# A change to a kernel

A Trainium2 kernel in raw Bass. Each change is traced through the code before it is run; then its result is given, and at the end why.

## The inputs

From the reference program:

~~~python
kernel_name = 'mk_lm_tower_d1_tok_ids256_r4_ca94a4'
~~~

The reference program's inputs, by name, type and shape:

~~~text
x: int32 [2, 1024]
L0_tok_embedding: float32 [32000, 64]
L0_tok_gates: float32 [32000]
L0_attn_ln_g: float32 [64]
L0_attn_ln_b: float32 [64]
L0_attn_w1: float32 [64, 64]
L0_attn_b1: float32 [64]
L0_attn_w2: float32 [64, 64]
L0_attn_b2: float32 [64]
L0_attn_w3: float32 [64, 64]
L0_attn_b3: float32 [64]
L0_attn_down_w: float32 [64, 128]
L0_attn_down_b: float32 [64]
L0_attn_hconv_w: float32 [64, 64, 3]
L0_attn_hconv_b: float32 [64]
L0_attn_f_inproj: float32 [2, 256, 64]
L0_attn_f_convw: float32 [2, 128, 4]
L0_attn_f_convb: float32 [2, 128]
L0_attn_f_xproj: float32 [2, 36, 128]
L0_attn_f_dtw: float32 [2, 128, 4]
L0_attn_f_dtb: float32 [2, 128]
L0_attn_f_Alog: float32 [2, 128, 16]
L0_attn_f_D: float32 [2, 128]
L0_attn_f_outw: float32 [2, 64, 128]
L0_attn_f_rms: float32 [2, 64]
L0_attn_b_inproj: float32 [2, 256, 64]
L0_attn_b_convw: float32 [2, 128, 4]
L0_attn_b_convb: float32 [2, 128]
L0_attn_b_xproj: float32 [2, 36, 128]
L0_attn_b_dtw: float32 [2, 128, 4]
L0_attn_b_dtb: float32 [2, 128]
L0_attn_b_Alog: float32 [2, 128, 16]
L0_attn_b_D: float32 [2, 128]
L0_attn_b_outw: float32 [2, 64, 128]
L0_attn_b_rms: float32 [2, 64]
L0_ffn_gate_w: float32 [64, 64]
L0_ffn_lattice_weights: float32 [64, 64, 64]
L0_ffn_out_w: float32 [64, 64]
L0_ffn_out_b: float32 [64]
L0_ffn_ln_g: float32 [64]
L0_ffn_ln_b: float32 [64]
~~~

## The kernel

This version passes the check below. Parts that the changes do not touch are left out, as marked.

~~~python
from contextlib import ExitStack
import concourse.bass as bass
from concourse import mybir
F32 = mybir.dt.float32
F32R = mybir.dt.float32r
I32 = mybir.dt.int32
U32 = mybir.dt.uint32
ALU = mybir.AluOpType
ACT = mybir.ActivationFunctionType
AX_X = mybir.AxisListType.X
P = 128
V, D = 32000, 64
NB, T = 2, 1024
J = T // P
NC = NB * J
# ... lines 16 to 18 left out
NG = DI // GR
H = 512
BLOCKS = 4
STEPS = 2 * NG
E, TOPK = 64, 6
ES, DS = 16, 8
NE, ND = E // ES, D // DS
NZ = NB * NE * ND
EPS = 1e-5
GATE_L = 1e9
# ... lines 29 to 31 left out
RMS, CONVB, DTB, WPACK = 1024, 1025, 1026, 1027
RES = NG + 1
IDN, SUM, ONE, IOTA, CEPS, C1, CPACK = 0, 128, 256, 384, 448, 449, 450
SEL, SELE, SPACK = 0, 1024, 1536
W1, W2, W3, DOWN, GATEW, OUTW, HCONV = 0, 64, 128, 192, 256, 320, 384
LNG, LNB, B1, HB, MPACK = 576, 577, 578, 579, 580
R_B2, R_DOWNB, R_LNG, R_LNB, R_B3, R_OUTB, R_FG, R_FB = range(8)
DA_RING, U_RING, DTA_RING, HC_RING, H_RING = 2, 3, 8, 8, 8
AHEAD = 4
LEAD = {5: 1, 6: 2, 7: 2, 8: 1, 15: 1, 16: 2, 17: 2, 18: 1}
CUT = 9
CLOSE = 7
PER_BLOCK = 25
# ... lines 45 to 50 stand in the diff
def step_no(unit, s):
    return 2 * STEPS * unit[0] + STEPS * unit[1] + s
def unit_no(unit):
    return 2 * unit[0] + unit[1]
def prep_no(unit, kind, k=0):
# ... lines 56 to 60 left out
    first = 0 if b else 1
# ... lines 62 to 68 left out
def x_no(slot, b, half):
    return 4 * slot + 2 * b + half + 1
def factor_steps(cur, nxt, s):
    def until(x):
# ... lines 73 to 85 stand in the diff
            prepare((0, 1), s)
    def rest_of_block(i, last):
        for s in range(CUT, STEPS):
            slot((i, 0), None, (i, 1), s)
            prepare((i, 1), s)
            if not last:
                normalise((i + 1, 0), s)
        for s in range(STEPS):
            slot((i, 1), (i, 0), None if last else (i + 1, 0), s)
            if not last:
                prepare((i + 1, 0), s)
                if s >= CUT:
                    normalise((i + 1, 1), s)
            elif s >= CLOSE:
                close(0, s - CLOSE)
        for s in range(CUT):
            slot(None if last else (i + 1, 0), (i, 1), None if last else (i + 1, 1), s)
            if not last:
                prepare((i + 1, 1), s)
            else:
                close(0, s + STEPS - CLOSE)
    with loop(0, BLOCKS - 1) as i:
        rest_of_block(i, False)
    rest_of_block(BLOCKS - 1, True)
def tower_kernel(nc, ids, table, wpack, outw, res, consts, spack, mpack, rows, lattice, out):
    with ExitStack() as ctx:
        def sb(name, shape, dt=F32):
            return ctx.enter_context(nc.sbuf_tensor(name, shape, dt))
        def sem(name):
            return ctx.enter_context(nc.semaphore(name))
# ... lines 116 to 118 left out
        bank = [ctx.enter_context(nc.psum_tensor(f"bank{i}", [P, H], F32)) for i in range(8)]
        da_bank, u_bank, y_bank, p_bank = bank[0:2], bank[2:5], bank[5:7], bank[7]
        cst = sb("cst", [P, CPACK])
        mix = sb("mix", [P, MPACK])
# ... lines 123 to 134 left out
        hn = sb("hn", [P, NC * D])
        x2 = sb("x2", [P, NC * D])
# ... lines 137 to 139 left out
        idx_u = sb("idx_u", [P, NC], U32)
        whole_i = sb("whole_i", [P, NC], I32)
# ... lines 142 to 145 left out
        def cut(n):
            place[0] += n
            assert place[0] <= 45600
            return arena[:, place[0] - n:place[0]]
        xs = cut(2 * NB * T)
# ... lines 151 to 159 left out
        hcr = [cut(H) for _ in range(HC_RING)]
        yz = [cut(H) for _ in range(2)]
        dta = [cut(H) for _ in range(DTA_RING)]
# ... lines 163 to 169 stand in the diff
        lat = cut(NE * ND * D)
        c_cat, c_feat = [cut(T) for _ in range(NB)], [cut(T) for _ in range(NB)]
        c_a, c_b, c_rest, c_weighed, c_x = ([cut(J * D) for _ in range(NB)] for _ in range(5))
        assert place[0] <= after_spare
        c_mean = [hn[:, b * J * D:(b + 1) * J * D] for b in range(NB)]
        c_gate = [x2[:, b * J * D:(b + 1) * J * D] for b in range(NB)]
        srep = [xs[:, k * T:(k + 1) * T] for k in range(NE)]
        place[0] = after_spare
        xrep = [cut(T) for _ in range(ND)]
        zring = [cut(T) for _ in range(ZRING)]
        x_stack, gate_stack = stack[0][:, 0:2 * T], stack[0][:, 2 * T:4 * T]
        def tiles(ap, w=D):
# ... lines 182 to 189 stand in the diff
            return small[:, n * NC + b * J:n * NC + (b + 1) * J]
        def of_tile(ap):
            return ap.unsqueeze(2).to_broadcast([P, J, D])
        def halves(ap):
            return [ap[:, 0:HALF], ap[:, HALF:2 * HALF]]
        ids_in, cst_in, mix_in, row_in, res_in, lat_in = (sem(n) for n in (
            "ids_in", "cst_in", "mix_in", "row_in", "res_in", "lat_in"))
# ... lines 197 to 205 stand in the diff
        x_ready, x_squared, r_ready = sem("x_ready"), sem("x_squared"), sem("r_ready")
        xn_ready, w_scaled, xi_ready, z_ready = sem("xn_ready"), sem("w_scaled"), sem("xi_ready"), sem("z_ready")
        prep_mm, prep_read = sem("prep_mm"), sem("prep_read")
        dt_abs, dt_exp, dt_log, dt_made, u_made, hi_made, lo_made = (sem(n) for n in (
            "dt_abs", "dt_exp", "dt_log", "dt_made", "u_made", "hi_made", "lo_made"))
        da_mm, u_mm, dta_ready = sem("da_mm"), sem("u_mm"), sem("dta_ready")
        last_saved = sem("last_saved")
        bx_done, scan_done, hc_done, hc_summed = sem("bx_done"), sem("scan_done"), sem("hc_done"), sem("hc_summed")
        yd_done, yz_done, out_mm = sem("yd_done"), sem("yz_done"), sem("out_mm")
        cat_act, cat_dve, down_made, down_step = sem("cat_act"), sem("cat_dve"), sem("down_made"), sem("down_step")
        q_turned, q_kept, y3_made = sem("q_turned"), sem("q_kept"), sem("y3_made")
        x3_turned, x3_kept, gate_made, gate_step = sem("x3_turned"), sem("x3_kept"), sem("gate_made"), sem("gate_step")
        gate_exp, rep_made, rep_kept = sem("gate_exp"), sem("rep_made"), sem("rep_kept")
        gate_turned, gate_high, gate_low = sem("gate_turned"), sem("gate_high"), sem("gate_low")
# ... lines 220 to 223 left out
        NZB = NZ // NB
# ... lines 225 to 229 left out
        made = 0
# ... lines 231 to 266 left out
        def second_bank(b, k):
            return bank[5] if b or k > 16 else bank[6]
        block = ctx.enter_context(nc.Block())
        @block.sync
        def _(sp):
# ... lines 272 to 309 left out
            for b in range(NB):
                sp.wait_ge(out_ready, b + 1)
                sp.dma_start(out[b].rearrange("(p j) d -> p (j d)", j=J), c_mean[b]).then_inc(stored, 16)
            sp.wait_ge(stored, 32)
        @block.gpsimd
        def _(pool):
            pool.wait_ge(idx_step, 5)
# ... lines 317 to 323 stand in the diff
                    return
                b, half = unit[1], t // NG
# ... lines 326 to 329 left out
                nc.gpsimd.tensor_tensor(hcr[t % HC_RING], hst[t % H_RING], crep[b][:, half * H:(half + 1) * H],
                                        ALU.mult).then_inc(hc_done, 1)
            def normalise(unit, s):
                i, b = unit
                w = unit_no(unit)
                if s == 23:
                    pool.wait_ge(r_ready, w + 1)
                    if not isinstance(i, int) or w > 0:
                        last = (i, 0) if b else (i - 1, 1)
                        pool.wait_ge(prep_read, prep_no(last, K_Z, 1))
                    nc.gpsimd.tensor_tensor(xn2[0:D, 3:3 + T], xs[0:D, bass.ds(x_at(i, b), T)],
                                            scr_r[0:D, :], ALU.mult).then_inc(xn_ready, 1)
            def prepare(unit, s):
                b, w = unit[1], unit_no(unit)
                if s == 18:
                    pool.wait_ge(dt_log, w + 1)
                    nc.gpsimd.tensor_tensor(dl, dl, scr_c, ALU.add).then_inc(dt_made, 1)
# ... lines 347 to 353 stand in the diff
                if m >= ZRING:
                    pool.wait_ge(z_used, m + 1 - ZRING)
                nc.gpsimd.tensor_tensor(zring[m % ZRING], x, scores, ALU.mult).then_inc(z_pool, 1)
# ... lines 357 to 401 stand in the diff
                if s == 10:
                    act.wait_ge(x_ready, x_no(i, b, 1))
                    if not isinstance(i, int) or w > 0:
                        act.wait_ge(xn_ready, w)
                    nc.scalar.activation(scr_r[0:D, :], xs[0:D, bass.ds(x_at(i, b), T)], ACT.Square) \
                        .then_inc(x_squared, 1)
                if s == 17:
                    for half, src in enumerate((p_bank, y_bank[1])):
                        act.wait_ge(prep_mm, prep_no(unit, K_MS, half))
                        nc.scalar.activation(scr_r[0:D, half * H:(half + 1) * H], src[0:D, :], ACT.Ln,
                                             bias=eps[0:D, :]).then_inc(prep_read, 1)
                    act.wait_ge(prep_read, prep_no(unit, K_MS, 1))
                    nc.scalar.activation(scr_r[0:D, :], scr_r[0:D, :], ACT.Exp, scale=-0.5).then_inc(r_ready, 1)
            def prepare(unit, s):
# ... lines 416 to 468 left out
            def factor(unit, t):
# ... lines 470 to 481 left out
                nc.scalar.activation(dta[t % DTA_RING], da_bank[t % DA_RING][:, :], ACT.Exp,
                                     scale=a_cur[:, g:g + 1]).then_inc(dta_ready, 1)
            def slot(cur, prev, nxt, s):
# ... lines 485 to 507 stand in the diff
                        nc.scalar.copy(c_feat[b][0:D, half * H:(half + 1) * H], src[0:D, :]).then_inc(x3_kept, 1)
                        cols = slice((2 * b + half) * H, (2 * b + half + 1) * H)
                        nc.scalar.copy(x_stack[0:D, cols], src[0:D, :]).then_inc(x3_high, 1)
                if k == 27:
                    act.wait_ge(gate_step, 9 * b + 2)
                    nc.scalar.activation(c_mean[b], c_mean[b], ACT.Exp).then_inc(gate_exp, 1)
                if k == 31:
                    for half, src in enumerate((p_bank, second_bank(b, k))):
                        act.wait_ge(gate_turned, 2 * b + half + 1)
                        cols = slice((2 * b + half) * H, (2 * b + half + 1) * H)
                        nc.scalar.copy(gate_stack[0:D, cols], src[0:D, :]).then_inc(gate_high, 1)
            def end(b, k):
                if k == 1:
# ... lines 521 to 530 stand in the diff
                    if (b, part) == (0, 0):
                        act.wait_ge(cat_act, 2)
# ... lines 533 to 540 left out
                for k in closing:
                    close(1, k)
                for b, k in ends:
# ... lines 544 to 571 stand in the diff
            nc.vector.tensor_scalar(idx_g[:, :], idx_f[:, :], 0.0, float(V), ALU.is_lt, ALU.mult).then_inc(idx_step, 1)
            dve.wait_ge(idx_step, 2)
            nc.vector.tensor_tensor(idx_f[:, :], idx_f[:, :], idx_g[:, :], ALU.add).then_inc(idx_step, 1)
            dve.wait_ge(idx_step, 3)
            nc.vector.tensor_scalar(idx_g[:, :], idx_f[:, :], 0.0, float(V - 1), ALU.max, ALU.min).then_inc(idx_step, 1)
            dve.wait_ge(idx_step, 4)
            nc.vector.tensor_copy(idx_u[:, :], idx_g[:, :]).then_inc(idx_step, 1)
            nc.vector.memset(xn2[:, :], 0.0).then_inc(xn_zero, 1)
            nc.vector.memset(x1p[:, :], 0.0).then_inc(x1_zero, 1)
            dve.wait_ge(res_in, 16)
            nc.vector.tensor_scalar(alog[:, :].rearrange("p (i g) -> p i g", g=NG),
                                    reside[:, :].rearrange("p (i g) -> p i g", g=RES)[:, :, 0:NG],
# ... lines 584 to 631 stand in the diff
                if s == 0 and b == 0:
                    dve.wait_ge(w_in, 16 * i + 16)
# ... lines 634 to 678 left out
            def slot(cur, prev, nxt, s):
# ... lines 680 to 703 left out
                    finish(prev, 1)
                if s == 6 and prev is not None:
# ... lines 706 to 712 stand in the diff
                    nc.vector.tensor_copy(c_cat[b][D:2 * D, :], xs[0:D, x_at(1, b):x_at(1, b) + T][:, ::-1]) \
                        .then_inc(cat_dve, 1)
# ... lines 715 to 724 left out
                if k == 5:
                    dve.wait_ge(down_step, d0 + 2)
                    nc.vector.tensor_tensor(h[:, mine], h[:, mine], hn[:, mine], ALU.add).then_inc(down_step, 1)
                if k == 6:
# ... lines 729 to 735 stand in the diff
                    dve.wait_ge(down_step, d0 + 4)
                    nc.vector.tensor_tensor(tiles(c_b[b]), tiles(c_a[b]), row_of(R_LNB, J), ALU.add) \
                        .then_inc(down_step, 1)
                if k == 10:
                    dve.wait_ge(down_step, d0 + 5)
                    nc.vector.tensor_tensor(c_a[b], c_b[b], x2[:, mine], ALU.mult).then_inc(down_step, 1)
# ... lines 742 to 787 left out
                if k == 29:
# ... lines 789 to 791 left out
                    nc.vector.tensor_tensor(tiles(c_gate[b]), tiles(c_weighed[b]), of_tile(stat_of(b, 10)),
                                            ALU.mult).then_inc(gate_step, 1)
                if k == 32:
                    for half, src in enumerate((p_bank, second_bank(b, k))):
                        cols = slice((2 * b + half) * H, (2 * b + half + 1) * H)
                        dve.wait_ge(gate_high, 2 * b + half + 1)
                        nc.vector.tensor_tensor(gate_stack[D:2 * D, cols], src[0:D, :],
                                                gate_stack[0:D, cols].bitcast(F32), ALU.subtract) \
# ... lines 800 to 806 stand in the diff
                if k == 4:
                    dve.wait_ge(end_step, e0 + 1)
                    for half, src in enumerate((bank[6 + b], bank[5])):
# ... lines 810 to 813 left out
                if k == 5:
                    dve.wait_ge(end_step, e0 + 3)
                    centre(n, b, c_rest[b], c_a[b])
                if k == 7:
# ... lines 818 to 824 stand in the diff
                    dve.wait_ge(end_step, e0 + 4)
                    nc.vector.tensor_tensor(tiles(c_a[b]), tiles(c_rest[b]), row_of(R_FB, J), ALU.add) \
                        .then_inc(end_step, 1)
# ... lines 828 to 834 stand in the diff
                        x, scores, after = factors(m)
                        dve.wait_ge(rep_kept, after)
                        if m >= ZRING:
                            dve.wait_ge(z_used, m + 1 - ZRING)
                        nc.vector.tensor_tensor(zring[m % ZRING], x, scores, ALU.mult).then_inc(z_dve, 1)
                for k in closing:
                    close(1, k)
                for b, k in ends:
                    end(b, k)
# ... lines 844 to 879 stand in the diff
                if more is None:
                    nc.tensor.matmul(dst, lhs, rhs, start=True, stop=True).then_inc(prep_mm, 1)
                else:
                    nc.tensor.matmul(dst, lhs, rhs, start=True, stop=False)
                    nc.tensor.matmul(dst, more[0], more[1], start=False, stop=True).then_inc(prep_mm, 1)
            def normalise(unit, s):
                w = unit_no(unit)
                if s in (14, 15):
                    half = s - 14
                    pe.wait_ge(x_squared, w + 1)
                    product(prep_no(unit, K_MS, half), (p_bank, y_bank[1])[half][:, :], cst[0:D, ONE:ONE + P],
                            scr_r[0:D, half * H:(half + 1) * H])
            def prepare(unit, s):
# ... lines 893 to 899 left out
                if s in (1, 3):
                    half = (s - 1) // 2
                    o = half * H
                    product(prep_no(unit, K_XI, half), p_bank[:, :], w_xi[:, 0:DI], xn2[:, o:o + H],
# ... lines 904 to 911 stand in the diff
                    product(prep_no(unit, K_DT), p_bank[:, 0:DI], wraw[0:RANK, X4:X4 + DI],
                            wraw[0:RANK, DTW:DTW + DI])
                if s in (10, 11):
                    half = s - 10
# ... lines 916 to 922 stand in the diff
                if s in (23, 25):
                    half = (s - 23) // 2
                    o = half * H
                    product(prep_no(unit, K_BC, 2 * half), p_bank[:, :], wraw[:, XB:XB + P], xi[b][:, o:o + H])
                    if half == 0 and not (isinstance(i, int) and w == 0):
                        last = (i, 0) if b else (i - 1, 1)
                        pe.wait_ge(x_ready, x_no(last[0] + 2, last[1], 0))
                    product(prep_no(unit, K_BC, 2 * half + 1), y_bank[0][:, :], wraw[:, XC:XC + P],
                            xi[b][:, o:o + H])
            def spread_step(unit, which, t, dst):
                half, k = divmod(t, NG)
                side, g = divmod(group_of(k), NG // 2)
                first = (2 * which + side) * T + half * H
                return nc.tensor.matmul(dst[:, :], sel[:, SEL + g * P:SEL + (g + 1) * P],
                                        stack[unit[1]][:, first:first + H], start=True, stop=True)
            def sum_states(unit, t0):
                half, k0 = divmod(t0, NG)
# ... lines 940 to 954 left out
                for k in range(k0, k0 + 4):
                    q, m = divmod(group_of(k), 4)
                    last = nc.tensor.matmul(y_bank[half][32 * q:32 * q + 32, :],
                                            cst[:, SUM + m * 32:SUM + (m + 1) * 32], hcr[(t0 + k - k0) % HC_RING],
                                            start=(k0 == 0), stop=(k0 == NG - 4), tile_position=(0, 32 * q))
                last.then_inc(hc_summed, 4)
            def out_product(unit, half):
                pe.wait_ge(yz_done, 2 * unit_no(unit) + half + 1)
                if unit[1] == 0 and half == 0:
                    pe.wait_ge(outw_in, 16 * unit[0] + 16)
# ... lines 965 to 970 stand in the diff
                    if t == 0:
                        pe.wait_ge(hi_moved, 64 * unit_no(unit) + 64)
                        pe.wait_ge(lo_moved, 64 * unit_no(unit) + 64)
                    back = U_RING if t >= U_RING else t + STEPS - (STEPS - 1 - (STEPS - 1 - t) % U_RING)
                    if not (isinstance(n, int) and n < U_RING):
                        pe.wait_ge(scan_done, n + 1 - back)
# ... lines 977 to 987 left out
                if s == 2 and prev is not None:
                    sum_states(prev, STEPS - 4)
                if s == 21 and cur is not None:
# ... lines 991 to 1002 stand in the diff
                    pe.wait_ge(cat_dve, b + 1)
                    if b == 0:
# ... lines 1005 to 1008 left out
                    for m in range(J):
                        last = nc.tensor.matmul(p_bank[:, m * D:(m + 1) * D], cat_v[:, m, :],
                                                mix[:, DOWN:DOWN + D], start=True, stop=True)
# ... lines 1012 to 1018 stand in the diff
                        last = nc.tensor.matmul(p_bank[:, m * D:(m + 1) * D], c_feat[b][0:D, m * P:(m + 1) * P],
                                                mix[0:D, W3:W3 + D], start=True, stop=True)
                    last.then_inc(y3_made, 1)
# ... lines 1022 to 1029 stand in the diff
                    for m in range(J):
                        last = nc.tensor.matmul(p_bank[:, m * D:(m + 1) * D], c_feat[b][0:D, m * P:(m + 1) * P],
                                                mix[0:D, GATEW:GATEW + D], start=True, stop=True)
                    last.then_inc(gate_made, 1)
# ... lines 1034 to 1040 stand in the diff
                    if b:
                        pe.wait_ge(end_step, 3)
                    for half, dst in enumerate((bank[6 + b], bank[5])):
                        r_ = slice(half * D, (half + 1) * D)
                        for m in range(4):
# ... lines 1046 to 1052 stand in the diff
                    pe.wait_ge(z_pool, pool_z.index(m) + 1)
                else:
                    pe.wait_ge(z_dve, dve_z.index(m) + 1)
                for half in range(2):
                    last = nc.tensor.matmul(bank[6 + b][half * D:(half + 1) * D, :], lat[:, n * D:(n + 1) * D],
# ... lines 1058 to 1065 left out
            for products, closing, ends in FFN_STEPS:
                for b, part in (part for m in products for part in SPREAD_AT.get(m, ())):
# ... lines 1068 to 1071 left out
                    first, src = (SELE + part * P, gate_stack) if part < NE else (SEL + (part - NE) * P, x_stack)
# ... lines 1073 to 1160 left out
~~~

## The check

Each version is built for the chip and then run in the instruction-level simulator with its race detector on. The run must end, and the outputs must be finite and agree with the reference within bounds. A version can fail by a data race, a semaphore race, a deadlock, NaN or inf, wrong values, a read of memory that it has not written, or a refusal by the build. The simulator fills memory that was never written with NaN and refuses most reads of bytes that still belong to an earlier tile.

## Change 1, to the kernel above

~~~diff
--- before.py
+++ after.py
@@ -45,6 +45,9 @@
 ARENA = 34000
 ZRING = 6
 END = 12
+OPEN, OPEN_LAG = 18, 6
+OPEN_AT, OPEN_LATE = {11: 12, 15: 13, 16: 14, 18: 15}, {5: 16, 6: 17}
+K_BC_SLOT = 23
 K_XI, K_Z, K_DT, K_DP, K_MS, K_BC = range(6)
 def group_of(k):
     return (k % 4) * 4 + k // 4
@@ -73,13 +76,22 @@
         return x + AHEAD + LEAD.get(x, 0)
     first = until(s - 1) + 1 if s > -AHEAD else 0
     return [(u, t % STEPS) for t in range(first, until(s) + 1) for u in ((cur if t < STEPS else nxt),) if u is not None]
-def run_slots(loop, slot, prepare, normalise, close):
+def run_slots(loop, slot, prepare, normalise, opening, close):
+    for k in range(OPEN):
+        opening(0, k)
+        if k >= OPEN_LAG:
+            opening(1, k - OPEN_LAG)
     for s in range(CUT, STEPS):
         normalise((0, 0), s)
+        if s in OPEN_AT:
+            opening(1, OPEN_AT[s])
     for s in range(STEPS):
         prepare((0, 0), s)
-        if s >= CUT:
-            normalise((0, 1), s)
+        if s in OPEN_LATE:
+            opening(1, OPEN_LATE[s])
+        if s == K_BC_SLOT - 1:
+            for m in range(CUT, STEPS):
+                normalise((0, 1), m)
     for s in range(-AHEAD, CUT):
         slot((0, 0), None, (0, 1), s)
         if s >= 0:
@@ -163,7 +175,8 @@
         hst_all = cut(H_RING * H)
         hst = [hst_all[:, k * H:(k + 1) * H] for k in range(H_RING)]
         place[0] = before_steps
-        work_a, work_b, feat_t, x1p = cut(T), cut(T), cut(NB * T), cut(NB * (T + 2))
+        o_a, o_b = ([cut(J * D) for _ in range(NB)] for _ in range(2))
+        feat_t, x1p = cut(NB * T), cut(NB * (T + 2))
         tok = cut(NC * (D + 1))
         sel_raw = cut(SPACK)
         place[0] = after_xs
@@ -182,8 +195,8 @@
             return ap.rearrange("p (c d) -> p c d", d=w)
         def stat(n):
             return small[:, n * NC:(n + 1) * NC]
-        def spread(ap, n=D):
-            return ap.unsqueeze(2).to_broadcast([P, NC, n])
+        def tok_of(b):
+            return tiles(tok, D + 1)[:, b * J:(b + 1) * J, :]
         def row_of(n, tiles_=NC):
             return row[:, n * D:(n + 1) * D].unsqueeze(1).to_broadcast([P, tiles_, D])
         def stat_of(b, n):
@@ -197,9 +210,11 @@
         w_in, outw_in, shifted = sem("w_in"), sem("outw_in"), sem("shifted")
         hi_moved, lo_moved = sem("hi_moved"), sem("lo_moved")
         sel_in, sel_done = sem("sel_in"), sem("sel_done")
-        idx_step, gathered, hard_step = sem("idx_step"), sem("gathered"), sem("hard_step")
+        idx_step, hard_step = sem("idx_step"), sem("hard_step")
+        gathered = [sem(f"gathered{b}") for b in range(NB)]
         tanh_done, h_done = sem("tanh_done"), sem("h_done")
-        ln_step, ln_square, ln_rstd, ln_log = sem("ln_step"), sem("ln_square"), sem("ln_rstd"), sem("ln_log")
+        ln_step, ln_square, ln_rstd, ln_log = ([sem(f"{n}{b}") for b in range(NB)]
+                                               for n in ("ln_step", "ln_square", "ln_rstd", "ln_log"))
         xl_turned, xl_kept, x1_made, x1_kept = sem("xl_turned"), sem("xl_kept"), sem("x1_made"), sem("x1_kept")
         x1_zero, x2_made, x2_kept, conv_made = sem("x1_zero"), sem("x2_made"), sem("x2_kept"), sem("conv_made")
         a_capped, a_exp, a_neg, a_copied, a_fetched, xn_zero = sem("a_capped"), sem("a_exp"), sem("a_neg"), sem("a_copied"), sem("a_fetched"), sem("xn_zero")
@@ -317,7 +332,7 @@
             for c in range(NC):
                 nc.gpsimd.indirect_dma_start(
                     tok[:, c * (D + 1):(c + 1) * (D + 1)], None, table[:, :],
-                    bass.IndirectOffsetOnAxis(ap=idx_u[:, c:c + 1], axis=0)).then_inc(gathered, 16)
+                    bass.IndirectOffsetOnAxis(ap=idx_u[:, c:c + 1], axis=0)).then_inc(gathered[c // J], 16)
             def slot(cur, prev, nxt, s):
                 unit, t = (cur, s - 1) if s >= 1 else (prev, STEPS - 1)
                 if s < 0 or unit is None:
@@ -347,7 +362,7 @@
                 if s == 20:
                     pool.wait_ge(dt_made, w + 1)
                     nc.gpsimd.tensor_tensor(uu, dl, xi[b], ALU.mult).then_inc(u_made, 1)
-            run_slots(pool.Fori, slot, prepare, normalise, lambda b, k: None)
+            run_slots(pool.Fori, slot, prepare, normalise, lambda b, k: None, lambda b, k: None)
             for m in pool_z:
                 x, scores, after = factors(m)
                 pool.wait_ge(rep_kept, after)
@@ -357,45 +372,45 @@
         @block.scalar
         def _(act):
             eps, one = cst[:, CEPS:CEPS + 1], cst[:, C1:C1 + 1]
-            def norm(n, src, sq):
-                act.wait_ge(ln_step, 5 * n + 3)
-                nc.scalar.activation(sq, src, ACT.Square).then_inc(ln_square, 1)
-                act.wait_ge(ln_step, 5 * n + 4)
-                nc.scalar.activation(stat(1), stat(0), ACT.Ln, bias=eps, scale=1.0 / D).then_inc(ln_log, 1)
-                act.wait_ge(ln_log, n + 1)
-                nc.scalar.activation(stat(2), stat(1), ACT.Exp, scale=-0.5).then_inc(ln_rstd, 1)
             def deviation(n, b):
-                act.wait_ge(ln_step, 5 * n + 4)
+                act.wait_ge(ln_step[b], 5 * n + 4)
                 nc.scalar.activation(stat_of(b, 1), stat_of(b, 0), ACT.Ln, bias=eps, scale=1.0 / D) \
-                    .then_inc(ln_log, 1)
-                act.wait_ge(ln_log, n + 1)
-                nc.scalar.activation(stat_of(b, 2), stat_of(b, 1), ACT.Exp, scale=-0.5).then_inc(ln_rstd, 1)
-            def square(n, src, sq):
-                act.wait_ge(ln_step, 5 * n + 3)
-                nc.scalar.activation(sq, src, ACT.Square).then_inc(ln_square, 1)
+                    .then_inc(ln_log[b], 1)
+                act.wait_ge(ln_log[b], n + 1)
+                nc.scalar.activation(stat_of(b, 2), stat_of(b, 1), ACT.Exp, scale=-0.5).then_inc(ln_rstd[b], 1)
+            def square(n, b, src, sq):
+                act.wait_ge(ln_step[b], 5 * n + 3)
+                nc.scalar.activation(sq, src, ACT.Square).then_inc(ln_square[b], 1)
             act.wait_ge(a_capped, 1)
             nc.scalar.activation(alog[:, :], alog[:, :], ACT.Exp).then_inc(a_exp, 1)
             act.wait_ge(sel_in, 16)
             nc.scalar.copy(sel[:, :], sel_raw).then_inc(sel_done, 1)
-            act.wait_ge(gathered, 16 * NC)
-            nc.scalar.activation(stat(3), tiles(tok, D + 1)[:, :, D], ACT.Tanh).then_inc(tanh_done, 1)
             act.wait_ge(cst_in, 16)
-            norm(0, work_a, work_b)
-            norm(1, work_a, work_b)
             act.wait_ge(mix_in, 16)
-            for q in range(4):
-                act.wait_ge(xl_turned, q + 1)
-                nc.scalar.activation(feat_t[0:D, q * H:(q + 1) * H], bank[q][0:D, :], ACT.Identity,
-                                     bias=mix[0:D, LNB:LNB + 1], scale=mix[0:D, LNG:LNG + 1]).then_inc(xl_kept, 1)
-            x1_v = x1p.rearrange("p (b t) -> p b t", b=NB)[0:D, :, 1:1 + T] \
-                .rearrange("p b (t j) -> p b j t", j=J)
-            for q in range(4):
-                act.wait_ge(x1_made, q + 1)
-                b, j = divmod(4 * q, J)
-                nc.scalar.activation(x1_v[:, b, j:j + 4, :], bank[4 + q][0:D, :].rearrange("p (j t) -> p j t", j=4),
-                                     ACT.Identity, bias=mix[0:D, B1:B1 + 1]).then_inc(x1_kept, 1)
             act.wait_ge(a_neg, 1)
             nc.scalar.copy(a_cur[:, :], neg_a[:, 0:NG]).then_inc(a_copied, 1)
+            def opening(b, k):
+                if k == 0:
+                    act.wait_ge(gathered[b], 16 * J)
+                    nc.scalar.activation(stat_of(b, 3), tok_of(b)[:, :, D], ACT.Tanh).then_inc(tanh_done, 1)
+                if k in (3, 8):
+                    square((k - 3) // 5, b, o_a[b], o_b[b])
+                if k in (5, 10):
+                    deviation((k - 5) // 5, b)
+                if k == 13:
+                    for half in range(2):
+                        q = 2 * b + half
+                        act.wait_ge(xl_turned, q + 1)
+                        nc.scalar.activation(feat_t[0:D, q * H:(q + 1) * H], bank[half][0:D, :], ACT.Identity,
+                                             bias=mix[0:D, LNB:LNB + 1], scale=mix[0:D, LNG:LNG + 1]) \
+                            .then_inc(xl_kept, 1)
+                if k == 15:
+                    x1_v = x1p[0:D, b * (T + 2) + 1:b * (T + 2) + 1 + T].rearrange("p (t j) -> p j t", j=J)
+                    for half in range(2):
+                        act.wait_ge(x1_made, 2 * b + half + 1)
+                        nc.scalar.activation(x1_v[:, 4 * half:4 * half + 4, :],
+                                             bank[2 + half][0:D, :].rearrange("p (j t) -> p j t", j=4),
+                                             ACT.Identity, bias=mix[0:D, B1:B1 + 1]).then_inc(x1_kept, 1)
             def normalise(unit, s):
                 i, b = unit
                 w = unit_no(unit)
@@ -485,23 +500,22 @@
                 for unit, t in factor_steps(cur, nxt, s):
                     factor(unit, t)
             def close(b, k):
-                n = 2 + 2 * b
                 if k == 0:
                     act.wait_ge(x_ready, x_no(BLOCKS + 1, b, 1))
                     act.wait_ge(prep_read, prep_no((BLOCKS - 1, 1), K_BC, 3))
                     nc.scalar.copy(c_cat[b][0:D, :], xs[0:D, x_at(0, b):x_at(0, b) + T]).then_inc(cat_act, 1)
                 if k == 5:
-                    square(n, c_a[b], c_b[b])
+                    square(2, b, c_a[b], c_b[b])
                 if k == 7:
-                    deviation(n, b)
+                    deviation(2, b)
                 if k == 12:
                     for half, src in enumerate((p_bank, second_bank(b, k))):
                         act.wait_ge(q_turned, 2 * b + half + 1)
                         nc.scalar.copy(c_feat[b][0:D, half * H:(half + 1) * H], src[0:D, :]).then_inc(q_kept, 1)
                 if k == 17:
-                    square(n + 1, c_x[b], c_mean[b])
+                    square(3, b, c_x[b], c_mean[b])
                 if k == 19:
-                    deviation(n + 1, b)
+                    deviation(3, b)
                 if k == 22:
                     for half, src in enumerate((p_bank, second_bank(b, k))):
                         act.wait_ge(x3_turned, 2 * b + half + 1)
@@ -521,10 +535,10 @@
                     act.wait_ge(z_used, NZB * (b + 1))
                     nc.scalar.copy(c_feat[b][:, 0:H], bank[6 + b][:, :]).then_inc(lat_kept, 1)
                 if k == 6:
-                    square(6 + b, c_a[b], c_b[b])
+                    square(4, b, c_a[b], c_b[b])
                 if k == 8:
-                    deviation(6 + b, b)
-            run_slots(act.Fori, slot, prepare, normalise, close)
+                    deviation(4, b)
+            run_slots(act.Fori, slot, prepare, normalise, opening, close)
             for products, closing, ends in FFN_STEPS:
                 for b, part in (part for m in products for part in SPREAD_AT.get(m, ())):
                     dst = srep[part] if part < NE else xrep[part - NE]
@@ -544,28 +558,18 @@
                     end(b, k)
         @block.vector
         def _(dve):
-            def norm(n, src, cen, sq, dst):
-                nc.vector.tensor_reduce(stat(4), tiles(src), AX_X, ALU.add).then_inc(ln_step, 1)
-                dve.wait_ge(ln_step, 5 * n + 1)
-                nc.vector.tensor_scalar(stat(5), stat(4), -1.0 / D, None, ALU.mult).then_inc(ln_step, 1)
-                dve.wait_ge(ln_step, 5 * n + 2)
-                nc.vector.tensor_tensor(tiles(cen), tiles(src), spread(stat(5)), ALU.add).then_inc(ln_step, 1)
-                dve.wait_ge(ln_square, n + 1)
-                nc.vector.tensor_reduce(stat(0), tiles(sq), AX_X, ALU.add).then_inc(ln_step, 1)
-                dve.wait_ge(ln_rstd, n + 1)
-                nc.vector.tensor_tensor(tiles(dst), tiles(cen), spread(stat(2)), ALU.mult).then_inc(ln_step, 1)
             def centre(n, b, src, cen):
-                nc.vector.tensor_reduce(stat_of(b, 4), tiles(src), AX_X, ALU.add).then_inc(ln_step, 1)
-                dve.wait_ge(ln_step, 5 * n + 1)
-                nc.vector.tensor_scalar(stat_of(b, 5), stat_of(b, 4), -1.0 / D, None, ALU.mult).then_inc(ln_step, 1)
-                dve.wait_ge(ln_step, 5 * n + 2)
-                nc.vector.tensor_tensor(tiles(cen), tiles(src), of_tile(stat_of(b, 5)), ALU.add).then_inc(ln_step, 1)
+                nc.vector.tensor_reduce(stat_of(b, 4), tiles(src), AX_X, ALU.add).then_inc(ln_step[b], 1)
+                dve.wait_ge(ln_step[b], 5 * n + 1)
+                nc.vector.tensor_scalar(stat_of(b, 5), stat_of(b, 4), -1.0 / D, None, ALU.mult).then_inc(ln_step[b], 1)
+                dve.wait_ge(ln_step[b], 5 * n + 2)
+                nc.vector.tensor_tensor(tiles(cen), tiles(src), of_tile(stat_of(b, 5)), ALU.add).then_inc(ln_step[b], 1)
             def sum_squares(n, b, sq):
-                dve.wait_ge(ln_square, n + 1)
-                nc.vector.tensor_reduce(stat_of(b, 0), tiles(sq), AX_X, ALU.add).then_inc(ln_step, 1)
+                dve.wait_ge(ln_square[b], n + 1)
+                nc.vector.tensor_reduce(stat_of(b, 0), tiles(sq), AX_X, ALU.add).then_inc(ln_step[b], 1)
             def scale(n, b, cen, dst):
-                dve.wait_ge(ln_rstd, n + 1)
-                nc.vector.tensor_tensor(tiles(dst), tiles(cen), of_tile(stat_of(b, 2)), ALU.mult).then_inc(ln_step, 1)
+                dve.wait_ge(ln_rstd[b], n + 1)
+                nc.vector.tensor_tensor(tiles(dst), tiles(cen), of_tile(stat_of(b, 2)), ALU.mult).then_inc(ln_step[b], 1)
             dve.wait_ge(ids_in, 16)
             nc.vector.tensor_copy(idx_f[:, :], idx_i[:, :]).then_inc(idx_step, 1)
             dve.wait_ge(idx_step, 1)
@@ -584,48 +588,68 @@
                                     LOG_MOST, None, ALU.min).then_inc(a_capped, 1)
             dve.wait_ge(a_exp, 1)
             nc.vector.tensor_scalar(neg_a[:, :], alog[:, :], -1.0, None, ALU.mult).then_inc(a_neg, 1)
-            g = tiles(tok, D + 1)[:, :, D]
-            dve.wait_ge(gathered, 16 * NC)
-            nc.vector.tensor_scalar(stat(6), g, GATE_L, 2.0 ** 23, ALU.mult, ALU.min).then_inc(hard_step, 1)
-            dve.wait_ge(hard_step, 1)
-            nc.vector.tensor_scalar(stat(6), stat(6), -2.0 ** 23, None, ALU.max).then_inc(hard_step, 1)
-            dve.wait_ge(hard_step, 2)
-            nc.vector.tensor_copy(whole_i[:, :], stat(6)).then_inc(hard_step, 1)
-            dve.wait_ge(hard_step, 3)
-            nc.vector.tensor_copy(stat(7), whole_i[:, :]).then_inc(hard_step, 1)
-            dve.wait_ge(hard_step, 4)
-            nc.vector.tensor_tensor(stat(6), stat(6), stat(7), ALU.subtract).then_inc(hard_step, 1)
-            dve.wait_ge(hard_step, 5)
-            nc.vector.scalar_tensor_tensor(stat(7), stat(6), 0.0, stat(6), ALU.is_lt, ALU.add).then_inc(hard_step, 1)
-            dve.wait_ge(hard_step, 6)
-            dve.wait_ge(tanh_done, 1)
-            nc.vector.scalar_tensor_tensor(stat(8), stat(7), 1.0 / GATE_L, stat(3), ALU.mult, ALU.mult) \
-                .then_inc(hard_step, 1)
-            dve.wait_ge(cst_in, 16)
-            nc.vector.tensor_tensor(tiles(work_a), cst[:, IOTA:IOTA + D].unsqueeze(1).to_broadcast([P, NC, D]),
-                                    spread(g), ALU.is_lt).then_inc(hard_step, 1)
-            dve.wait_ge(hard_step, 8)
-            nc.vector.tensor_tensor(tiles(work_b), tiles(work_a), spread(stat(8)), ALU.add).then_inc(hard_step, 1)
-            dve.wait_ge(hard_step, 9)
-            nc.vector.tensor_tensor(tiles(h[:, :]), tiles(tok, D + 1)[:, :, 0:D], tiles(work_b), ALU.mult) \
-                .then_inc(h_done, 1)
-            dve.wait_ge(h_done, 1)
-            norm(0, h[:, :], work_a, work_b, hn[:, :])
-            dve.wait_ge(ln_step, 5)
-            norm(1, hn[:, :], work_a, work_b, work_b)
-            dve.wait_ge(row_in, 16)
-            dve.wait_ge(x2_made, 2)
-            for q in range(2):
-                nc.vector.tensor_tensor(tiles(halves(x2)[q]), tiles(bank[q][:, :]), row_of(R_B2, J), ALU.add) \
-                    .then_inc(x2_kept, 1)
-            for q in range(4):
-                dve.wait_ge(conv_made, q + 1)
-                nc.vector.tensor_scalar(xs[0:D, q * H:(q + 1) * H], bank[2 + q][0:D, :], mix[0:D, HB:HB + 1], None,
-                                        ALU.add).then_inc(x_ready, 1)
-            for b in range(NB):
-                dve.wait_ge(x_ready, 2 * b + 2)
-                nc.vector.tensor_copy(xs[0:D, (NB + b) * T:(NB + b + 1) * T],
-                                      xs[0:D, b * T:(b + 1) * T][:, ::-1]).then_inc(x_ready, 2)
+            def opening(b, k):
+                mine = slice(b * J * D, (b + 1) * J * D)
+                g, whole, k0 = tok_of(b)[:, :, D], whole_i[:, b * J:(b + 1) * J], 9 * b
+                if k == 0:
+                    dve.wait_ge(gathered[b], 16 * J)
+                    nc.vector.tensor_scalar(stat_of(b, 6), g, GATE_L, 2.0 ** 23, ALU.mult, ALU.min) \
+                        .then_inc(hard_step, 1)
+                    dve.wait_ge(hard_step, k0 + 1)
+                    nc.vector.tensor_scalar(stat_of(b, 6), stat_of(b, 6), -2.0 ** 23, None, ALU.max) \
+                        .then_inc(hard_step, 1)
+                    dve.wait_ge(hard_step, k0 + 2)
+                    nc.vector.tensor_copy(whole, stat_of(b, 6)).then_inc(hard_step, 1)
+                    dve.wait_ge(hard_step, k0 + 3)
+                    nc.vector.tensor_copy(stat_of(b, 7), whole).then_inc(hard_step, 1)
+                    dve.wait_ge(hard_step, k0 + 4)
+                    nc.vector.tensor_tensor(stat_of(b, 6), stat_of(b, 6), stat_of(b, 7), ALU.subtract) \
+                        .then_inc(hard_step, 1)
+                    dve.wait_ge(hard_step, k0 + 5)
+                    nc.vector.scalar_tensor_tensor(stat_of(b, 7), stat_of(b, 6), 0.0, stat_of(b, 6), ALU.is_lt,
+                                                   ALU.add).then_inc(hard_step, 1)
+                    dve.wait_ge(hard_step, k0 + 6)
+                    dve.wait_ge(tanh_done, b + 1)
+                    nc.vector.scalar_tensor_tensor(stat_of(b, 8), stat_of(b, 7), 1.0 / GATE_L, stat_of(b, 3),
+                                                   ALU.mult, ALU.mult).then_inc(hard_step, 1)
+                    dve.wait_ge(cst_in, 16)
+                    nc.vector.tensor_tensor(tiles(o_a[b]), cst[:, IOTA:IOTA + D].unsqueeze(1).to_broadcast([P, J, D]),
+                                            of_tile(g), ALU.is_lt).then_inc(hard_step, 1)
+                if k == 1:
+                    dve.wait_ge(hard_step, k0 + 8)
+                    nc.vector.tensor_tensor(tiles(o_b[b]), tiles(o_a[b]), of_tile(stat_of(b, 8)), ALU.add) \
+                        .then_inc(hard_step, 1)
+                    dve.wait_ge(hard_step, k0 + 9)
+                    nc.vector.tensor_tensor(tiles(h[:, mine]), tok_of(b)[:, :, 0:D], tiles(o_b[b]), ALU.mult) \
+                        .then_inc(h_done, 1)
+                if k == 2:
+                    dve.wait_ge(h_done, b + 1)
+                    centre(0, b, h[:, mine], o_a[b])
+                if k in (4, 9):
+                    sum_squares((k - 4) // 5, b, o_b[b])
+                if k == 6:
+                    scale(0, b, o_a[b], hn[:, mine])
+                if k == 7:
+                    dve.wait_ge(ln_step[b], 5)
+                    centre(1, b, hn[:, mine], o_a[b])
+                if k == 11:
+                    scale(1, b, o_a[b], o_b[b])
+                if k == 15:
+                    dve.wait_ge(row_in, 16)
+                    dve.wait_ge(x2_made, b + 1)
+                    nc.vector.tensor_tensor(tiles(x2[:, mine]), tiles(bank[4][:, :]), row_of(R_B2, J), ALU.add) \
+                        .then_inc(x2_kept, 1)
+                if k == 17:
+                    for half in range(2):
+                        q = 2 * b + half
+                        dve.wait_ge(conv_made, q + 1)
+                        nc.vector.tensor_scalar(xs[0:D, q * H:(q + 1) * H], bank[half][0:D, :],
+                                                mix[0:D, HB:HB + 1], None, ALU.add).then_inc(x_ready, 1)
+                    dve.wait_ge(x_ready, 2 * b + 2)
+                    back = nc.vector.tensor_copy(xs[0:D, (NB + b) * T:(NB + b + 1) * T],
+                                                 xs[0:D, b * T:(b + 1) * T][:, ::-1])
+                    if b == 1:
+                        back.then_inc(x_ready, 4)
             def prepare(unit, s):
                 i, b = unit
                 w = unit_no(unit)
@@ -706,7 +730,7 @@
                     add_out(prev, 1)
             def close(b, k):
                 mine = slice(b * J * D, (b + 1) * J * D)
-                n, d0, g0 = 2 + 2 * b, 7 * b, 9 * b
+                n, d0, g0 = 2, 7 * b, 9 * b
                 if k == 0:
                     dve.wait_ge(x_ready, x_no(BLOCKS + 1, b, 1))
                     dve.wait_ge(prep_read, prep_no((BLOCKS - 1, 1), K_BC, 3))
@@ -729,7 +753,7 @@
                     sum_squares(n, b, c_b[b])
                 if k == 8:
                     scale(n, b, c_a[b], c_b[b])
-                    dve.wait_ge(ln_step, 5 * n + 5)
+                    dve.wait_ge(ln_step[b], 5 * n + 5)
                     nc.vector.tensor_tensor(tiles(c_a[b]), tiles(c_b[b]), row_of(R_LNG, J), ALU.mult) \
                         .then_inc(down_step, 1)
                 if k == 9:
@@ -800,7 +824,7 @@
                             .then_inc(gate_low, 1)
             def end(b, k):
                 mine = slice(b * J * D, (b + 1) * J * D)
-                e0, n = 5 * b, 6 + b
+                e0, n = 5 * b, 4
                 if k == 0:
                     nc.vector.tensor_tensor(tiles(c_x[b]), tiles(c_x[b]), row_of(R_OUTB, J), ALU.add) \
                         .then_inc(end_step, 1)
@@ -818,7 +842,7 @@
                     sum_squares(n, b, c_b[b])
                 if k == 9:
                     scale(n, b, c_a[b], c_b[b])
-                    dve.wait_ge(ln_step, 5 * n + 5)
+                    dve.wait_ge(ln_step[b], 5 * n + 5)
                     nc.vector.tensor_tensor(tiles(c_rest[b]), tiles(c_b[b]), row_of(R_FG, J), ALU.mult) \
                         .then_inc(end_step, 1)
                 if k == 10:
@@ -828,7 +852,7 @@
                 if k == 11:
                     dve.wait_ge(end_step, e0 + 5)
                     nc.vector.tensor_tensor(c_mean[b], c_a[b], h[:, mine], ALU.add).then_inc(out_ready, 1)
-            run_slots(dve.Fori, slot, prepare, lambda unit, s: None, close)
+            run_slots(dve.Fori, slot, prepare, lambda unit, s: None, opening, close)
             for products, closing, ends in FFN_STEPS:
                 for m in products:
                     if m in dve_z:
@@ -844,36 +868,45 @@
         @block.tensor
         def _(pe):
             ident = cst[:, IDN:IDN + P]
-            def turn(src, q, made):
-                for m in range(4):
-                    c = 4 * q + m
-                    last = nc.tensor.transpose(bank[q][0:D, m * P:(m + 1) * P], src[:, c * D:(c + 1) * D], ident)
-                last.then_inc(made, 1)
             pe.wait_ge(cst_in, 16)
+            pe.wait_ge(mix_in, 16)
             pe.wait_ge(sel_done, 1)
-            pe.wait_ge(ln_step, 10)
-            for q in range(4):
-                turn(work_b, q, xl_turned)
-            pe.wait_ge(mix_in, 16)
-            for q in range(4):
-                pe.wait_ge(xl_kept, q + 1)
-                nc.tensor.matmul(bank[4 + q][0:D, :], mix[0:D, W1:W1 + D], feat_t[0:D, q * H:(q + 1) * H],
-                                 start=True, stop=True).then_inc(x1_made, 1)
-            for q in range(2):
-                for m in range(J):
-                    c = J * q + m
-                    last = nc.tensor.matmul(bank[q][:, m * D:(m + 1) * D], feat_t[0:D, c * P:(c + 1) * P],
-                                            mix[0:D, W2:W2 + D], start=True, stop=True)
-                last.then_inc(x2_made, 1)
-            pe.wait_ge(x1_kept, 4)
-            pe.wait_ge(x1_zero, 1)
-            for q in range(4):
-                b, half = divmod(q, 2)
-                for k in range(3):
-                    first = b * (T + 2) + half * H + k
-                    last = nc.tensor.matmul(bank[2 + q][0:D, :], mix[0:D, HCONV + k * D:HCONV + (k + 1) * D],
-                                            x1p[0:D, first:first + H], start=(k == 0), stop=(k == 2))
-                last.then_inc(conv_made, 1)
+            def turn_batch(src, banks, made):
+                for half, dst in enumerate(banks):
+                    for m in range(4):
+                        c = 4 * half + m
+                        last = nc.tensor.transpose(dst[0:D, m * P:(m + 1) * P], src[:, c * D:(c + 1) * D], ident)
+                    last.then_inc(made, 1)
+            def opening(b, k):
+                if k == 12:
+                    pe.wait_ge(ln_step[b], 10)
+                    if b:
+                        pe.wait_ge(x_ready, 2)
+                    turn_batch(o_b[b], bank[0:2], xl_turned)
+                if k == 14:
+                    if b:
+                        pe.wait_ge(x1_kept, 2)
+                    for half in range(2):
+                        q = 2 * b + half
+                        pe.wait_ge(xl_kept, q + 1)
+                        nc.tensor.matmul(bank[2 + half][0:D, :], mix[0:D, W1:W1 + D], feat_t[0:D, q * H:(q + 1) * H],
+                                         start=True, stop=True).then_inc(x1_made, 1)
+                    if b:
+                        pe.wait_ge(x2_kept, 1)
+                    for m in range(J):
+                        c = J * b + m
+                        last = nc.tensor.matmul(bank[4][:, m * D:(m + 1) * D], feat_t[0:D, c * P:(c + 1) * P],
+                                                mix[0:D, W2:W2 + D], start=True, stop=True)
+                    last.then_inc(x2_made, 1)
+                if k == 16:
+                    pe.wait_ge(x1_kept, 2 * b + 2)
+                    pe.wait_ge(x1_zero, 1)
+                    for half in range(2):
+                        for m in range(3):
+                            first = b * (T + 2) + half * H + m
+                            last = nc.tensor.matmul(bank[half][0:D, :], mix[0:D, HCONV + m * D:HCONV + (m + 1) * D],
+                                                    x1p[0:D, first:first + H], start=(m == 0), stop=(m == 2))
+                        last.then_inc(conv_made, 1)
             def product(n, dst, lhs, rhs, more=None, back=2):
                 if not (isinstance(n, int) and n <= back):
                     pe.wait_ge(prep_read, n - back)
@@ -904,8 +937,6 @@
                             (w_xi[:, DI:2 * DI], xn2[:, o + 2:o + 2 + H]))
                 if s in (2, 4):
                     half = (s - 2) // 2
-                    if half == 0 and isinstance(i, int) and w == 0:
-                        pe.wait_ge(x_ready, 8)
                     o = half * H + 3
                     product(prep_no(unit, K_Z, half), y_bank[0][:, :], w_z[:, :], xn2[0:D, o:o + H])
                 if s == 6 and b == 0:
@@ -916,7 +947,7 @@
                     o = half * H
                     if half == 0:
                         pe.wait_ge(xi_ready, w + 1)
-                    else:
+                    elif not (isinstance(i, int) and w == 0):
                         pe.wait_ge(x_ready, x_no(i + 1, b, 1))
                     product(prep_no(unit, K_DP, half), (p_bank, y_bank[1])[half][:, :], w_dt[:, :],
                             xi[b][:, o:o + H], back=1 if b == 0 and half == 0 else 2)
@@ -965,6 +996,10 @@
                 nc.tensor.matmul(y_bank[half][0:D, :], out_w[:, :], yz[half], start=True, stop=True) \
                     .then_inc(out_mm, 1)
             def slot(cur, prev, nxt, s):
+                if s == -AHEAD:
+                    pe.wait_ge(x_ready, 8)
+                    pe.wait_ge(x1_kept, 4)
+                    pe.wait_ge(x2_kept, 2)
                 unit, t = (cur, s + 1) if s + 1 < STEPS else (nxt, 0)
                 if unit is not None and s + 1 >= 0:
                     n = step_no(unit, t)
@@ -991,12 +1026,6 @@
                     out_product(cur, 0)
                 if s == 5 and prev is not None:
                     out_product(prev, 1)
-            def turn_batch(src, b, k, made):
-                for half, dst in enumerate((p_bank, second_bank(b, k))):
-                    for m in range(4):
-                        c = 4 * half + m
-                        last = nc.tensor.transpose(dst[0:D, m * P:(m + 1) * P], src[:, c * D:(c + 1) * D], ident)
-                    last.then_inc(made, 1)
             def close(b, k):
                 if k == 1:
                     pe.wait_ge(cat_act, b + 1)
@@ -1012,7 +1041,7 @@
                     last.then_inc(down_made, 1)
                 if k == 11:
                     pe.wait_ge(down_step, 7 * b + 6)
-                    turn_batch(c_a[b], b, k, q_turned)
+                    turn_batch(c_a[b], (p_bank, second_bank(b, k)), q_turned)
                 if k == 13:
                     pe.wait_ge(q_kept, 2 * b + 2)
                     for m in range(J):
@@ -1022,8 +1051,8 @@
                 if k == 21:
                     if b == 0:
                         pe.wait_ge(x_ready, x_no(BLOCKS + 1, 1, 0))
-                    pe.wait_ge(ln_step, 5 * (3 + 2 * b) + 5)
-                    turn_batch(c_x[b], b, k, x3_turned)
+                    pe.wait_ge(ln_step[b], 20)
+                    turn_batch(c_x[b], (p_bank, second_bank(b, k)), x3_turned)
                 if k == 24:
                     pe.wait_ge(x3_kept, 2 * b + 2)
                     pe.wait_ge(x3_low, 2 * b + 1)
@@ -1034,7 +1063,7 @@
                 if k == 30:
                     pe.wait_ge(gate_step, 9 * b + 9)
                     pe.wait_ge(x3_low, 2 * b + 2)
-                    turn_batch(c_gate[b], b, k, gate_turned)
+                    turn_batch(c_gate[b], (p_bank, second_bank(b, k)), gate_turned)
             def end(b, k):
                 if k == 3:
                     pe.wait_ge(lat_kept, b + 1)
@@ -1046,7 +1075,7 @@
                             last = nc.tensor.matmul(dst[:, m * D:(m + 1) * D], c_feat[b][r_, m * P:(m + 1) * P],
                                                     mix[r_, OUTW:OUTW + D], start=True, stop=True)
                         last.then_inc(proj_made, 1)
-            run_slots(pe.Fori, slot, prepare, normalise, close)
+            run_slots(pe.Fori, slot, prepare, normalise, opening, close)
             def use_product(m):
                 b, n = divmod(m, NZB)
                 if m in pool_z:
~~~

### Trace

1. Hunks in order.
- Constants: `OPEN`, `OPEN_LAG`, `OPEN_AT`, `OPEN_LATE`, `K_BC_SLOT`.
- `run_slots`: new argument `opening`; `normalise((0, 1), ·)` moves to one burst after `prepare((0, 0), 22)`.
- Arena: `work_a`, `work_b` become `o_a`, `o_b`, per batch.
- Helpers: `spread` goes, `tok_of` comes.
- Semaphores: `gathered` and the four `ln_*` become lists.
- Pool: gathers count on `gathered[c // J]`.
- ACT and DVE: `norm` goes; the opening is per batch; LayerNorm numbers in close and end become 2, 3, 4.
- PE: the opening uses banks 0-4; `x_ready` 8 moves from K_Z to slot -4, with `x1_kept` 4 and `x2_kept` 2; the K_DP wait is skipped at w == 0.

2. Arena. `NC*D` is 1024 = T. Old work areas took 2T; `o_a`, `o_b` take 4 × 512 = 2048. `feat_t`, `x1p`, `tok` and `sel_raw` keep their offsets, so no space changes.

3. Gathers. c = 0..7 add 16 each to `gathered[0]`, 8..15 to `gathered[1]`. The wait is `16 * J` = 128, the full sum of eight DMAs. The Trainium skill's DMA page warns that partial counts prove nothing; 128 is complete, so batch 0's `tok` has landed.

4. Does `hard_step` count properly? In k == 0 eight increments are made (min, max, two copies, subtract, two fused ops, is_lt), and k == 1 adds the ninth. Batch 1 starts at k0 = 9, after `opening(0, 1)`. Its waits 10..18 are met only by its own increments. `tanh_done` is b + 1: ACT issues batch 0 at k = 0 and batch 1 at k = 6, as DVE does.

5. LayerNorm counts. Each n adds five to `ln_step[b]`: three in `centre`, one in `sum_squares`, one in `scale`. Opening n = 0, 1 ends at 10, which is PE's `ln_step[b], 10`. Close n = 2, 3 ends at 20, PE's `ln_step[b], 20`. End n = 4 waits 23 for its square. `ln_square`, `ln_log` and `ln_rstd` go 1..5 per batch. Part of the second close norm stands in left-out lines; its ACT side prints `square(3, b, ...)` and `deviation(3, b)`, which matches n + 1 = 3.

6. Can the interleaving of the first 18 trips hang? DVE centre 0 of batch 0 at k = 2, ACT square at 3, DVE sum at 4, ACT deviation at 5, DVE scale at 6. Batch 1 does these six trips later. At k = 8 ACT squares n = 1 after DVE's k = 7; at k = 9 ACT squares batch 1, needing DVE's `opening(1, 2)` at k = 8. PE 12, ACT 13, PE 14, ACT and DVE 15, PE 16, DVE 17 each wait for another of these engines only at an earlier k. No cycle.

7. Batch 1 tail. It runs 12 at s = 11, 13 at 15, 14 at 16, 15 at 18, then 16 and 17 at prepare s = 5 and 6.
- PE at s = 11 waits `x_ready` 2, from DVE k = 17 of batch 0.
- PE MS products at s = 14, 15 need `x_squared` 1, from ACT s = 10, which needs `x_ready` 2.
- ACT at 15 needs `xl_turned` 3, 4, from PE s = 11.
- PE at 16 needs `xl_kept` 4, `x1_kept` 2 and `x2_kept` 1.
- ACT at 17 reads MS, then at 18 needs `x1_made` 4.
- PE at prepare 5 needs `x1_kept` 4; DVE at 6 needs `conv_made` 4.
All sources stand earlier in their queues. The printed lines hold no cycle; readers in ACT's left-out prepare lines cannot be traced.

8. Banks 0-4.
- Banks 0, 1: turn (b0), ACT read, conv (b0), DVE read, turn (b1). Conv follows `xl_kept` 2, taken in k == 14. Turn b1 follows `x_ready` 2, after both DVE reads.
- Banks 2, 3: x1 of batch 1 follows `x1_kept` 2.
- Bank 4: x2 of batch 1 follows `x2_kept` 1.
- First slot: `da_bank` is 0-1 and `u_bank` 2-4. `x_ready` 8, `x1_kept` 4 and `x2_kept` 2 cover every last reader, and this stands before the slot's products.
- Normalise and prepare use only `p_bank` = 7 and `y_bank` = 5, 6, which the new opening never touches. So dropping the waits at K_Z and K_DP for w == 0 exposes no opening reader. For w == 0, reuse there by these products is held by `product`'s `prep_read` wait.
- The convs use start on m == 0 in a bank of their own; no two groups are open in one bank.

9. `x_ready`. Values: 1, 2 for batch 0, 3, 4 for batch 1, then one +4 on the batch 1 reverse copy, giving 8. Is the batch 0 reverse copy, which has no increment, ordered for its readers? Slot 1 readers wait for `x_no(1, 0, 1)` = 6 or more, reached only at 8. That increment belongs to a later VectorE instruction; the Trainium skill calls that queue strict FIFO and says that engine-attached increments fire on completion. It warns that a held-back drain is no visibility fence for a directly following read; here there are later DVE ops and a wait on 4 between. Closed, with a small remainder over how the detector models it. The first later value is `x_no(2, 0, 0)` = 9, so numbering continues.

10. Moved normalise((0, 1)). PE numbers products. Old order: prepare s = 1..11, MS at 14, 15, then K_BC at 23. New: MS after prepare 22, still before 23, with no printed product between 12 and 22. The numbering of `prep_mm` holds. ACT square waits `x_ready` 4 and `xn_ready` 1; its `x_ready` 4 comes from DVE at prepare 6, before 22. Pool writes `xn2` after `r_ready` 2 and `prep_read` at K_Z 1 of (0, 0); its own prepare work at 18 and 20 is already issued, so `dt_made` and `u_made` are not held up.

11. Overlays. Is `x1p` or `feat_t` overwritten while PE reads them? Step rings are written from slot -4 on: `dta` needs `da_mm`, after PE's wait for `x_ready` 8, so after every opening read. The allocation of `xi`, `dl` and `scr_r` is left out; `before_steps` by its name and position starts the step rings. `scr_r` could already be written at `x_ready` 2, beside PE's batch 1 conv.

12. `x1p` memset against ACT's write: `x1_made` follows `ln_step[b]` 10, a DVE increment after the memset; PE also waits `x1_zero`. The view for batch b starts at b(T+2)+1, the same columns as before. Operands of the new calls keep the old shapes halved to J = 8 tiles.

13. Weighing. No certain fault appears. The riskiest access is the first slot's matmul into banks 0-4 after the overlapped opening, closed by `pe.wait_ge(x_ready, 8)` with `x1_kept` 4 and `x2_kept` 2. Next is the unsignalled reverse copy, closed by the +4 behind it. The residue is unprinted prepare and allocation lines, where a race would be the likeliest failure. The forecast is a pass.

Verdict before the run: it passes the check (chance of passing: 86 in 100).

### Result

The version passed the check.

## Why change 1 passed

A near version failed with a semaphore race:

~~~text
SemaphoreRace: DVE (I-2053) waits for semaphore $114 gathered >= 128, which can be met by Pool (I-186) (incremented it to 16), Pool (I-189) (incremented it to 32), Pool (I-192) (incremented it to 48), Pool (I-195) (incremented it to 64), Pool (I-198) (incremented it to 80), Pool (I-201) (incremented it to 96), Pool (I-204) (incremented it to 112), Pool (I-207) (incremented it to 128) and also by Pool (I-210) (incremented it to 144), Pool (I-213) (incremented it to 160), Pool (I-216) (incremented it to 176), Pool (I-219) (incremented it to 192), Pool (I-222) (incremented it to 208), Pool (I-225) (incremented it to 224), Pool (I-228) (incremented it to 240), Pool (I-231) (incremented it to 256 [cut]
~~~

From that version to this one:

~~~diff
--- before.py
+++ after.py
@@ -211,5 +211,6 @@
         hi_moved, lo_moved = sem("hi_moved"), sem("lo_moved")
         sel_in, sel_done = sem("sel_in"), sem("sel_done")
-        idx_step, gathered, hard_step = sem("idx_step"), sem("gathered"), sem("hard_step")
+        idx_step, hard_step = sem("idx_step"), sem("hard_step")
+        gathered = [sem(f"gathered{b}") for b in range(NB)]
         tanh_done, h_done = sem("tanh_done"), sem("h_done")
         ln_step, ln_square, ln_rstd, ln_log = ([sem(f"{n}{b}") for b in range(NB)]
@@ -332,5 +333,5 @@
                 nc.gpsimd.indirect_dma_start(
                     tok[:, c * (D + 1):(c + 1) * (D + 1)], None, table[:, :],
-                    bass.IndirectOffsetOnAxis(ap=idx_u[:, c:c + 1], axis=0)).then_inc(gathered, 16)
+                    bass.IndirectOffsetOnAxis(ap=idx_u[:, c:c + 1], axis=0)).then_inc(gathered[c // J], 16)
             def slot(cur, prev, nxt, s):
                 unit, t = (cur, s - 1) if s >= 1 else (prev, STEPS - 1)
@@ -391,5 +392,5 @@
             def opening(b, k):
                 if k == 0:
-                    act.wait_ge(gathered, 16 * J * (b + 1))
+                    act.wait_ge(gathered[b], 16 * J)
                     nc.scalar.activation(stat_of(b, 3), tok_of(b)[:, :, D], ACT.Tanh).then_inc(tanh_done, 1)
                 if k in (3, 8):
@@ -592,5 +593,5 @@
                 g, whole, k0 = tok_of(b)[:, :, D], whole_i[:, b * J:(b + 1) * J], 9 * b
                 if k == 0:
-                    dve.wait_ge(gathered, 16 * J * (b + 1))
+                    dve.wait_ge(gathered[b], 16 * J)
                     nc.vector.tensor_scalar(stat_of(b, 6), g, GATE_L, 2.0 ** 23, ALU.mult, ALU.min) \
                         .then_inc(hard_step, 1)
~~~

The easiest place to break was the split of the token gathers. All sixteen `indirect_dma_start` calls are issued without a wait between them, and batch 0's opening now starts before batch 1's gathers need to be done. With one semaphore, batch 0 waits for `16 * J * (b + 1)` = 128. The message lists Pool increments I-186 to I-207, which bring it to 128, and then I-210 onward, which are batch 1's gathers and can meet the same wait. Eight increments of 16 from any mix of the sixteen DMAs reach 128, so some of batch 0's columns of `tok` may not have landed.

The passing version writes `.then_inc(gathered[c // J], 16)` and waits `gathered[b], 16 * J`. Only c = 0..7 feed `gathered[0]` and only c = 8..15 feed `gathered[1]`, so 128 is each one's full sum. The rule stands in the message and in the Trainium skill's DMA page, which says that DMAs in flight must not share a semaphore that is waited on part-way. The kernel before the change was safe because it waited for `16 * NC` = 256, the total of all sixteen. The near version's effect on a chip: not run.

The trace in hindsight. The forecast was right. Step 3 decided it: 128 is the full sum of eight DMAs on each semaphore, which is what the near version lacked. Step 10 holds in "New: MS after prepare 22, still before 23": the call stands after `prepare((0, 0), s)` at s = 22. Its "no printed product between 12 and 22" is true of the printed lines, but some of the prepare lines are left out. Step 9's doubt about the reverse copy without an increment is settled for the checker by the pass; `back.then_inc(x_ready, 4)` takes the count from 4 to 8. Step 11 left the placement of `scr_r` open, as its allocation is not printed; the pass settles that for the simulator only. Steps 7 and 10 also rested on left-out lines.

To carry over. When a change splits one wait on many unordered DMAs into per-batch waits, check that each batch's DMAs have their own semaphore and that each wait equals its full sum.
